# A change to a kernel

A Trainium2 kernel in Tile for eight cores. Each change is traced through the code before it is run; then its result is given, and at the end why.

## The inputs

From the reference program:

~~~python
kernel_name = 'mk_adaln_d1_jaxref_r8_3ce4e8'
_drawn_inputs = setup_float32
def setup_float32(seed: int=0):
    np.random.seed(seed)
    _w = jnp.asarray
    def _L0_attn_setup():
        import jax, jax.numpy as jnp
        import numpy as np
        B, S, D = (4, 256, 128)
        H = 16
        HD = D // H
        key = jax.random.key(0)
        ks = jax.random.split(key, 5)
        x = jax.random.normal(ks[0], (B, S, D), dtype=jnp.float32)
        w_qkv = jax.random.normal(ks[1], (3 * D, D), dtype=jnp.float32) * (1.0 / np.sqrt(D))
        b_qkv = jax.random.normal(ks[2], (3 * D,), dtype=jnp.float32) * 0.01
        w_out = jax.random.normal(ks[3], (D, D), dtype=jnp.float32) * (1.0 / np.sqrt(D))
        b_out = jax.random.normal(ks[4], (D,), dtype=jnp.float32) * 0.01
        return {'x': x, 'w_qkv': w_qkv, 'b_qkv': b_qkv, 'w_out': w_out, 'b_out': b_out}
    _L0_attn_in = _L0_attn_setup()
    def _L0_ffn_setup():
        import jax, jax.numpy as jnp
        import numpy as np
        import math
        DMODEL = 128
        DFF = 512
        NUM_EXPERTS = 8
        TOPK = 2
        CAP_FACTOR = 1.25
        EPS = 1.1920929e-07
        def _trunc_normal(key, shape, fan_in, scale=1.0):
            std = scale * (1.0 / fan_in) ** 0.5
            return jax.random.truncated_normal(key, -2.0, 2.0, shape, jnp.float32) * std
        key = jax.random.key(0)
        ks = jax.random.split(key, 5)
        return {'x': jax.random.normal(ks[0], (2, 256, DMODEL), jnp.float32), 'router_weight': _trunc_normal(ks[1], (NUM_EXPERTS, DMODEL), DMODEL), 'ff_pre_act_weight': _trunc_normal(ks[2], (NUM_EXPERTS, DFF, DMODEL), DMODEL), 'gate_weight': _trunc_normal(ks[3], (NUM_EXPERTS, DFF, DMODEL), DMODEL), 'ff_post_act_weight': _trunc_normal(ks[4], (NUM_EXPERTS, DMODEL, DFF), DFF)}
    _L0_ffn_in = _L0_ffn_setup()
    _L0_c = _w((lambda *s: np.random.randn(*s).astype(np.float32) * 0.05)(4, 128))
    _L0_wmod = _w((lambda *s: np.random.randn(*s).astype(np.float32) * 0.05)(128, 6 * 128) * 128 ** (-0.5))
    _d = {'L0_attn_x': _L0_attn_in['x'], 'L0_attn_w_qkv': _L0_attn_in['w_qkv'], 'L0_attn_b_qkv': _L0_attn_in['b_qkv'], 'L0_attn_w_out': _L0_attn_in['w_out'], 'L0_attn_b_out': _L0_attn_in['b_out'], 'L0_ffn_router_weight': _L0_ffn_in['router_weight'], 'L0_ffn_ff_pre_act_weight': _L0_ffn_in['ff_pre_act_weight'], 'L0_ffn_gate_weight': _L0_ffn_in['gate_weight'], 'L0_ffn_ff_post_act_weight': _L0_ffn_in['ff_post_act_weight'], 'L0_c': _L0_c, 'L0_wmod': _L0_wmod}
    _x0 = _d['L0_attn_x']
    _d['L0_attn_x'] = jax.random.normal(jax.random.fold_in(jax.random.key(0), 1), (4, 1024, 128), dtype=_x0.dtype)
    del _x0
    return _d
def setup_float32(seed=0):
    import zlib
    import numpy as np
    out = dict(_drawn_inputs(seed))
    spreads = {}
    factors = {'L0_attn_b_qkv': 8.0, 'L0_attn_b_out': 8.0}
    for name, (base, spread) in spreads.items():
        noise = np.random.default_rng([zlib.crc32(name.encode()), seed]).standard_normal(out[name].shape)
        drawn = base * np.exp(spread * noise) if base else spread * noise
        out[name] = jnp.asarray(drawn.astype(out[name].dtype))
    for name, factor in factors.items():
        out[name] = (out[name] * factor).astype(out[name].dtype)
    return out
def setup_inputs():
    return {k: jnp.asarray(v).astype(jnp.bfloat16) for k, v in setup_float32(0).items()}
~~~

## The kernel

This version passes the check below.

~~~python
import contextlib
import numpy as np
import ml_dtypes
import concourse.bass as bass
import concourse.tile as tile
from concourse import mybir
from concourse.kernels.custom_comms.mesh import tile_mesh_allgather_device
F32 = mybir.dt.float32
BF = mybir.dt.bfloat16
ALU = mybir.AluOpType
ACTF = mybir.ActivationFunctionType
AX = mybir.AxisListType
GROUPS = [list(range(8))]
ALLC = ("core_a", "core_b", "hbm")
NEG = -1.0e30
CAP = 64
def input_shard_spec():
    return {
        "L0_attn_x": (("core_a", "core_b"), None, None),
        "L0_c": (("core_a", "core_b"), None),
        "L0_ffn_ff_pre_act_weight": (ALLC, None, None),
        "L0_ffn_gate_weight": (ALLC, None, None),
        "L0_ffn_ff_post_act_weight": (ALLC, None, None),
    }
def _consts():
    ident = np.eye(128, dtype=np.float32)
    tri = np.triu(np.ones((128, 128), np.float32), 1)
    iota = np.tile(np.arange(1, CAP + 1, dtype=np.float32)[None, :], (128, 1))
    ones = np.ones((128, 128), np.float32)
    hm = np.zeros((128, 16), np.float32)
    for h in range(16):
        hm[8 * h : 8 * h + 8, h] = 1.0
    shared = np.concatenate([ident, hm, tri, iota, ones], axis=1)
    per = []
    for p in (0, 1):
        k = np.arange(128)[:, None]
        q = np.arange(64)[None, :]
        m = np.where(k < 64, (k <= q), p == 1).astype(np.float32)
        perm = np.roll(np.eye(128, dtype=np.float32), 64 * p, axis=1)
        per.append(np.concatenate([perm, m, m], axis=1))
    return (
        shared.astype(ml_dtypes.bfloat16),
        np.stack(per).astype(ml_dtypes.bfloat16),
    )
def kernel(tc, ins, outs):
    nc = tc.nc
    x_d = ins["L0_attn_x"]
    wqkv_d, bqkv_d = ins["L0_attn_w_qkv"], ins["L0_attn_b_qkv"]
    wo_d, bo_d = ins["L0_attn_w_out"], ins["L0_attn_b_out"]
    rw_d = ins["L0_ffn_router_weight"]
    wpre_d, wgate_d, wpost_d = (
        ins["L0_ffn_ff_pre_act_weight"],
        ins["L0_ffn_gate_weight"],
        ins["L0_ffn_ff_post_act_weight"],
    )
    c_d, wmod_d = ins["L0_c"], ins["L0_wmod"]
    out_d = outs[0]
    shared_np, per_np = _consts()
    cs_d = nc.inline_tensor(shared_np, name="cshared")
    cm_d = nc.inline_tensor(per_np, name="cper")
    with (
        contextlib.ExitStack() as stack,
        tc.tile_pool(name="const", bufs=1) as cp,
        tc.tile_pool(name="work", bufs=2) as wp,
        tc.tile_pool(name="small", bufs=3) as sp,
        tc.tile_pool(name="pp", bufs=4) as ppool,
        tc.tile_pool(name="psS", bufs=2, space=bass.MemoryType.PSUM) as psS,
        tc.tile_pool(name="psG", bufs=1, space=bass.MemoryType.PSUM) as psG,
        tc.tile_pool(name="psY", bufs=1, space=bass.MemoryType.PSUM) as psY,
        tc.tile_pool(name="psM", bufs=1, space=bass.MemoryType.PSUM) as psM,
    ):
        dum = cp.tile([128, 1], F32, name="dum")
        half = cp.tile([128, 1], F32, name="half")
        xt = cp.tile([128, 8, 128], BF, name="xt")
        xn = x_d[0].rearrange("(j t) d -> t j d", t=128)
        cc_ = cp.tile([128, 1], BF, name="ccol")
        wmod = cp.tile([128, 768], BF, name="wmod")
        cs0 = cp.tile([128, 144], BF, name="cs0")
        cs1 = cp.tile([128, 320], BF, name="cs1")
        ident, hm16 = cs0[:, 0:128], cs0[:, 128:144]
        tri, iota1, ones = cs1[:, 0:128], cs1[:, 128:192], cs1[:, 192:320]
        wq_n = cp.tile([128, 3, 128], BF, name="wq_n")
        bq = cp.tile([128, 4], BF, name="bq")
        cper = cp.tile([128, 256], BF, name="cper")
        perm, mk128 = cper[:, 0:128], cper[:, 128:256]
        we_n = cp.tile([128, 3, 512], BF, name="we_n")
        xv2 = x_d[0].rearrange("(m s h i) d -> s h i m d", s=2, h=2, i=64)
        xo = cp.tile([128, 4, 128], BF, name="xo")
        wo_n = cp.tile([128, 128], BF, name="wo_n")
        rw_n = cp.tile([8, 128], BF, name="rw_n")
        V = cp.tile([128, 8, 16, 9], BF, name="V")
        mine = [cp.tile([128, 128], BF, name=f"mine{i}") for i in range(4)]
        every = [cp.tile([128, 8, 128], BF, name=f"every{i}") for i in range(4)]
        wmine = cp.tile([128, 1536], BF, name="wmine")
        wall = cp.tile([128, 8, 1536], BF, name="wall")
        mhalf = half[:]
        cc = stack.enter_context(tc.collective(replica_groups=GROUPS, shared_outs=[wall[:]] + [t[:] for t in every], sems=5))
        wsem, *osem = cc.sems
        ET = mybir.EngineType
        sched = stack.enter_context(contextlib.ExitStack())
        sched.enter_context(tc.manual_schedule(engines={ET.PE, ET.Activation, ET.DVE, ET.Pool, ET.SP}))
        nc.sync.dma_start(out=xt[:, 0:2], in_=xn[:, 0:2])
        nc.vector.memset(dum[:], 0.0)
        nc.vector.memset(half[:], -0.5)
        wz = cp.tile([128, 512], BF, name="wz")
        nc.vector.memset(wz[:], 0.0)
        def warm(k, n=512):
            wt = psS.tile([128, 2, 512], F32, name="warm", tag="S")
            for _ in range(k):
                nc.tensor.matmul(wt[:, 0, 0:n], lhsT=wz[:, 0:128], rhs=wz[:, 0:n], start=True, stop=True, skip_group_check=True)
        warm(7)
        nc.scalar.activation(dum[:], dum[:], ACTF.Exp)
        nc.scalar.dma_start(out=cc_[:], in_=c_d.rearrange("a p -> p a"))
        nc.sync.dma_start(out=wmod[:], in_=wmod_d[:, :])
        nc.scalar.dma_start(out=cs0[:], in_=cs_d[:, 0:144])
        nc.scalar.dma_start(out=wq_n[:], in_=wqkv_d.rearrange("(k o) d -> o k d", k=3))
        nc.gpsimd.dma_start(out=bq[:, 0:3], in_=bqkv_d.rearrange("(k o) -> o k", k=3))
        par = nc.sync.partition_id() % 2
        nc.sync.dma_start(out=cper[:], in_=cm_d[bass.ds(par, 1)].squeeze(0))
        nc.scalar.dma_start(out=xt[:, 2:4], in_=xn[:, 2:4])
        nc.sync.dma_start(out=xt[:, 4:8], in_=xn[:, 4:8])
        nc.sync.dma_start(out=cs1[:], in_=cs_d[:, 144:464])
        nc.sync.dma_start(
            out=we_n[:, 0].rearrange("p (c d) -> p c d", c=4),
            in_=wgate_d[0].rearrange("(c f) d -> f c d", c=4),
        )
        nc.sync.dma_start(
            out=we_n[:, 1].rearrange("p (c d) -> p c d", c=4),
            in_=wpre_d[0].rearrange("(c f) d -> f c d", c=4),
        )
        nc.sync.dma_start(out=we_n[:, 2], in_=wpost_d[0])
        nc.sync.dma_start(out=wo_n[:], in_=wo_d[:, :])
        nc.sync.dma_start(out=rw_n[:], in_=rw_d[:, :])
        nc.sync.dma_start(out=bq[:, 3:4], in_=bo_d.rearrange("(o k) -> o k", k=1))
        nc.sync.dma_start(out=xo[0:64], in_=xv2[1][bass.ds(par, 1)].squeeze(0))
        nc.sync.dma_start(out=xo[64:128], in_=xv2[0][bass.ds(par, 1)].squeeze(0))
        st = cp.tile([128, 8, 6], F32, name="st1")
        mv = cp.tile([128, 8, 2], F32, name="mv1")
        rstd = cp.tile([128, 8], F32, name="rstd1")
        ve = cp.tile([128, 8], F32, name="ve1")
        xh = cp.tile([128, 8, 128], BF, name="xh")
        hT = cp.tile([128, 8, 128], BF, name="hT")
        QT = cp.tile([128, 512], BF, name="QT")
        KT = cp.tile([128, 1024], BF, name="KT")
        Qb = cp.tile([128, 4, 16, 128], BF, name="Qb")
        wT = cp.tile([128, 3, 128], BF, name="wT")
        mod = cp.tile([128, 8], F32, name="mod")
        oc = cp.tile([128, 2], F32, name="oc")
        qb = cp.tile([128, 2], F32, name="qb")
        gg = cp.tile([128, 2], F32, name="gg")
        hm = cp.tile([128, 16, 128], BF, name="hm_x")
        def gg_chain():
            sgn = sp.tile([128, 2], F32, name="sgn")
            gv = mod[:, 2:6:3]
            nc.vector.tensor_scalar(sgn[:], gv, 0.0, 2.0, ALU.is_ge, ALU.mult)
            nc.vector.tensor_scalar(sgn[:], sgn[:], -1.0, None, ALU.add)
            nc.vector.tensor_tensor(gg[:], gv, sgn[:], ALU.mult)
            nc.vector.scalar_tensor_tensor(gg[:], gg[:], 0.25, sgn[:], ALU.max, ALU.mult)
        def ln_stats(a, b):
            for j in range(a, b):
                nc.vector.bn_stats(st[:, j], xt[:, j])
            for j in range(a, b):
                nc.vector.bn_aggr(mv[:, j], st[:, j])
            nc.vector.tensor_scalar(ve[:, a:b], mv[:, a:b, 1], 1e-5, None, ALU.add)
            nc.gpsimd.tensor_tensor(rstd[:, a:b], ve[:, a:b], mhalf.to_broadcast([128, b - a]), ALU.pow)
        def ln_xh(a, b):
            for j in range(a, b):
                nc.vector.tensor_scalar(xh[:, j], xt[:, j], mv[:, j, 0:1], rstd[:, j : j + 1], ALU.subtract, ALU.mult)
        def perm_mm(tp, a, b):
            for j in range(a, b):
                nc.tensor.matmul(tp[:, (j - a) * 128 : (j - a + 1) * 128], lhsT=xh[:, j], rhs=perm, start=True, stop=True, skip_group_check=True)
        def q_mm(ps, i):
            nc.tensor.matmul(ps[:, 0:64], lhsT=wT[:, 0], rhs=hT[:, 2 * i + 1, 0:64], start=True, stop=True, skip_group_check=True)
            nc.tensor.matmul(ps[:, 64:128], lhsT=wT[:, 0], rhs=hT[:, 2 * i, 0:64], start=True, stop=True, skip_group_check=True)
        def qb_mul(eng, i, a, b):
            eng.tensor_tensor(Qb[:, i, a:b], QT[:, i * 128 : (i + 1) * 128].unsqueeze(1).to_broadcast([128, b - a, 128]), hm[:, a:b], ALU.mult)
        def v_evac(eng, ps, a, b):
            o, n = V[:, a:b, :, 0:8], ps.rearrange("p (j h e) -> p j h e", j=b - a, h=16)
            if eng is nc.scalar:
                eng.activation(o, n, ACTF.Copy)
            else:
                eng.tensor_copy(o, n)
        th = sp.tile([128, 1], F32, name="cth")
        nc.scalar.activation(th[:], cc_[:], ACTF.Tanh, scale=0.5)
        ln_stats(0, 2)
        th2 = sp.tile([128, 1], F32, name="cth2")
        nc.vector.tensor_scalar(th2[:], th[:], 0.5, 0.5, ALU.mult, ALU.add)
        sc = sp.tile([128, 1], BF, name="csil")
        nc.vector.tensor_tensor(sc[:], th2[:], cc_[:], ALU.mult)
        modp = psM.tile([128, 512], F32, name="m", tag="m")
        tpw = psG.tile([128, 1024], BF, name="tpw", tag="g")
        for k in range(6):
            nc.tensor.matmul(modp[:, k : k + 1], lhsT=wmod[:, k * 128 : (k + 1) * 128], rhs=sc[:], start=(k == 0), stop=True, skip_group_check=True)
        warm(1, 256)
        for k in range(3):
            nc.tensor.transpose(tpw[:, k * 128 : (k + 1) * 128], wq_n[:, k, :], ident)
        nc.scalar.activation(hm[:, 0:8], hm16[:, 0:8].unsqueeze(2).to_broadcast([128, 8, 128]), ACTF.Copy)
        nc.scalar.activation(mod[:, 0:6], modp[:, 0:6], ACTF.Copy)
        ln_xh(0, 2)
        nc.vector.tensor_scalar(oc[:], mod[:, 1:5:3], 1.0, None, ALU.add)
        nc.gpsimd.tensor_scalar(qb[:, 0:1], bq[:, 0:1], 8.0 ** -0.5, None, ALU.mult)
        nc.gpsimd.tensor_copy(qb[:, 1:2], bq[:, 1:2])
        ln_stats(2, 4)
        gg_chain()
        nc.scalar.activation(wT[:].rearrange("p a b -> p (a b)"), tpw[:, 0:384], ACTF.Copy)
        Pd = [cp.tile([128, 2, 512], BF, name=f"Pd{n}") for n in range(4)]
        P0 = [cp.tile([128, 2, 512], BF, name=f"P0{n}") for n in range(3)]
        for t in P0:
            nc.gpsimd.memset(t[:, :, 192:256], 0.0)
            nc.gpsimd.memset(t[:, :, 448:512], 0.0)
        nc.gpsimd.memset(V[:, :, :, 8:9], 1.0)
        warm(1, 128)
        ps0 = psS.tile([128, 1024], F32, name="ps0", tag="S")
        ps1 = psS.tile([128, 1024], F32, name="ps1", tag="S")
        perm_mm(ps0, 0, 2)
        nc.scalar.activation(hT[:, 0:2].rearrange("p a b -> p (a b)"), ps0[:, 0:256], ACTF.Identity, bias=mod[:, 0:1], scale=oc[:, 0:1])
        nc.scalar.activation(hm[:, 8:12], hm16[:, 8:12].unsqueeze(2).to_broadcast([128, 4, 128]), ACTF.Copy)
        nc.tensor.matmul(ps1[:, 0:512], lhsT=wz[:, 0:128], rhs=wz[:], start=True, stop=True, skip_group_check=True)
        q_mm(ps1[:, 0:128], 0)
        nc.tensor.matmul(ps1[:, 512:768], lhsT=wT[:, 1], rhs=hT[:, 0:2].rearrange("p a b -> p (a b)"), start=True, stop=True, skip_group_check=True)
        for j in range(2):
            nc.tensor.matmul(ps0[:, 512 + j * 128 : 640 + j * 128], lhsT=hT[:, j], rhs=wT[:, 2], start=True, stop=True, skip_group_check=True)
        nc.scalar.activation(QT[:, 0:128], ps1[:, 0:128], ACTF.Identity, bias=qb[:, 0:1], scale=8.0 ** -0.5)
        nc.vector.tensor_scalar(KT[:, 0:256], ps1[:, 512:768], qb[:, 1:2], None, ALU.add)
        qb_mul(nc.vector, 0, 0, 4)
        nc.scalar.activation(hm[:, 12:16], hm16[:, 12:16].unsqueeze(2).to_broadcast([128, 4, 128]), ACTF.Copy)
        v_evac(nc.scalar, ps0[:, 512:768], 0, 2)
        for z in range(1, 4):
            qb_mul(nc.vector, 0, 4 * z, 4 * z + 4)
        ln_xh(2, 4)
        for t in Pd:
            nc.gpsimd.memset(t[:, :, 448:512], 0.0)
        ln_stats(4, 8)
        woT = cp.tile([128, 136], BF, name="woT")
        rwT = woT[:, 128:136]
        dgs = cp.tile([128, 128], BF, name="dgs")
        gbb = cp.tile([128, 128], F32, name="gbb")
        def prep(a, b, tiles, late):
            n = b - a
            if late:
                ln_xh(a, b)
            ps = psG.tile([128, 512], F32, name="psx", tag="g")
            perm_mm(ps, a, b)
            o = hT[:, a:b].rearrange("p a b -> p (a b)")
            if late:
                yield 1, False, False
                nc.vector.tensor_scalar(o, ps[:, 0 : n * 128], oc[:, 0:1], mod[:, 0:1], ALU.mult, ALU.add)
            else:
                nc.scalar.activation(o, ps[:, 0 : n * 128], ACTF.Identity, bias=mod[:, 0:1], scale=oc[:, 0:1])
            yield 1, late, False
            nt = len(tiles) * 128
            psv = psG.tile([128, 512], F32, name="psv", tag="p")
            psq = psM.tile([128, 512], F32, name="m", tag="m")[:] if late else psv[:, 256:512]
            for t, i in enumerate(tiles):
                q_mm(psq[:, t * 128 : t * 128 + 128], i)
            nc.tensor.matmul(ps[:, 0 : n * 128], lhsT=wT[:, 1], rhs=o, start=True, stop=True, skip_group_check=True)
            for j in range(a, b):
                nc.tensor.matmul(psv[:, (j - a) * 128 : 128 + (j - a) * 128], lhsT=hT[:, j], rhs=wT[:, 2], start=True, stop=True, skip_group_check=True)
            yield 1, False, late
            q0 = tiles[0] * 128
            nc.scalar.activation(QT[:, q0 : q0 + nt], psq[:, 0:nt], ACTF.Identity, bias=qb[:, 0:1], scale=8.0 ** -0.5)
            nc.vector.tensor_scalar(KT[:, a * 128 : b * 128], ps[:, 0 : n * 128], qb[:, 1:2], None, ALU.add)
            if late:
                yield 0, False, False
                add(pool_qb([3]), 4)
            v_evac(nc.vector, psv[:, 0 : n * 128], a, b)
            for z in range(4):
                if late:
                    yield 1, False, False
                qb_mul(nc.vector, tiles[0], 4 * z, 4 * z + 4)
            if not late:
                add(preps[2])
        def pool_qb(tiles):
            for i in tiles:
                for z in range(4):
                    qb_mul(nc.gpsimd, i, 4 * z, 4 * z + 4)
                    yield 2, False, False
        def misc_setup():
            wo_s = cp.tile([128, 128], BF, name="wo_s")
            nc.vector.tensor_scalar(wo_s[:], wo_n[:], gg[:, 0:1], None, ALU.mult)
            dg = cp.tile([128, 128], BF, name="dg")
            nc.vector.tensor_scalar(dg[:], ident, gg[:, 1:2], None, ALU.mult)
            bog = sp.tile([128, 2], F32, name="bog")
            nc.vector.tensor_tensor(bog[:, 0:1], bq[:, 3:4], gg[:, 0:1], ALU.mult)
            yield 1, True, False
            tp = psM.tile([128, 1024], BF, name="m", tag="m")
            nc.tensor.transpose(tp[:, 0:128], wo_s[:], ident)
            nc.tensor.transpose(tp[:, 128:136], rw_n[:], ident[0:8, 0:8])
            yield 1, False, True
            nc.vector.tensor_copy(woT[:], tp[:, 0:136])
            bcp = psM.tile([128, 512], F32, name="m", tag="m")
            nc.tensor.matmul(bcp[:, 0:128], lhsT=ones, rhs=dg[:], start=True, stop=True, skip_group_check=True)
            nc.tensor.matmul(bcp[:, 128:129], lhsT=woT[:, 0:128], rhs=bq[:, 2:3], start=True, stop=True, skip_group_check=True)
            yield 1, False, True
            nc.vector.tensor_tensor(bog[:, 1:2], bog[:, 0:1], bcp[:, 128:129], ALU.add)
            nc.vector.tensor_scalar(dgs[:], ident, bog[:, 1:2], None, ALU.mult)
            nc.vector.tensor_copy(gbb[:], bcp[:, 0:128])
            yield 1, False, False
        def weights():
            for m in range(3):
                yield 0, True, False
                tp = psM.tile([128, 1024], BF, name="m", tag="m")
                for c in range(4):
                    nc.tensor.transpose(tp[:, c * 128 : (c + 1) * 128], we_n[:, m, c * 128 : (c + 1) * 128], ident)
                yield 1, False, True
                nc.vector.tensor_copy(wmine[:, m * 512 : (m + 1) * 512], tp[:, 0:512])
            yield 1, False, False
            cc.remote_dma_broadcast_einops(wall[:], wmine[:], remote_sem=wsem, repeat="R p f -> S p R f")
            cc.wait_inc(wsem, 16, acquire=[wall[:]], expected_ns=9000)
            yield 1, False, False
        ov = out_d.rearrange("b (m s h i) d -> s m i h b d", s=2, h=2, i=64)
        cnt = {"d": 0, "z": 0}
        mk = mk128.unsqueeze(1).to_broadcast([128, 2, 128])
        def tile_units(i):
            out = []
            if i == 0:
                for hh in range(4):
                    pt = P0[cnt["z"] % 3]
                    cnt["z"] += 1
                    pieces = []
                    for bk in range(2):
                        for s in range(2):
                            h = hh * 4 + bk * 2 + s
                            pieces.append((bk, s * 256, h, 0, 0, 128))
                            pieces.append((bk, s * 256 + 128, h, 1, 0, 64))
                    vw = lambda t: t[:].rearrange("p b (s c) -> p b s c", s=2)[:, :, :, 0:192]
                    ms = []
                    for bk in range(2):
                        ms.append((nc.vector, lambda t, bk=bk: t[:, bk].rearrange("p (s c) -> p s c", s=2)[:, :, 64:192], mk))
                    out.append((i, pieces, pt, vw, ms))
                return out
            if i == 1:
                segs = [([0, 1, 2, 3], 0, True)]
            elif i == 2:
                segs = [([0, 1, 2], 0, False), ([3, 4, 5], 128, True)]
            else:
                segs = [([0, 1, 2, 3], 0, False), ([4, 5, 6, 7], 0, True)]
            for hp in range(8):
                for js, off, dg_ in segs:
                    pieces = []
                    for bk in range(2):
                        h = hp * 2 + bk
                        col = off
                        for j in js:
                            w = 64 if j == 2 * i + 1 else 128
                            pieces.append((bk, col, h, j, 0, w))
                            col += w
                    if dg_:
                        pt = Pd[cnt["d"] % 4]
                        cnt["d"] += 1
                        ms = [(nc.vector, lambda t: t[:, :, 320:448], mk)]
                    else:
                        pt = None
                        ms = []
                    vw = lambda t, off=off, col=col: t[:, :, off:col]
                    out.append((i, pieces, pt, vw, ms))
            return out
        def emit_qk(u):
            i, pieces = u[0], u[1]
            S = psS.tile([128, 2, 512], F32, name="Sc", tag="S")
            nc.tensor.matmul(S[:, 0, 0:256], lhsT=wz[:, 0:128], rhs=wz[:, 0:256], start=True, stop=True, skip_group_check=True)
            for (bk, col, h, j, qo, w) in pieces:
                nc.tensor.matmul(
                    S[:, bk, col : col + w],
                    lhsT=KT[:, j * 128 : (j + 1) * 128],
                    rhs=Qb[:, i, h, qo : qo + w],
                    start=True, stop=True, skip_group_check=True,
                )
            return S
        def emit_exp(u, S):
            pt = u[2]
            if pt is None:
                pt = ppool.tile([128, 2, 512], BF, name="Pf")
            nc.scalar.activation(u[3](pt), u[3](S), ACTF.Exp)
            for (eng, sl, m_) in u[4]:
                eng.tensor_tensor(sl(pt), sl(pt), m_, ALU.mult)
            return pt
        def emit_pv(u, pt, y, first):
            for (bk, col, h, j, qo, w) in u[1]:
                nc.tensor.matmul(
                    y[:, h, :], lhsT=pt[:, bk, col : col + 128], rhs=V[:, j, h, :],
                    start=first, stop=True, skip_group_check=True,
                )
                first = False
        def post(i, y):
            rD = sp.tile([128, 16], F32, name="rD")
            nc.vector.reciprocal(rD[:], y[:, :, 8])
            yn = wp.tile([128, 16, 8], BF, name="yn")
            nc.vector.tensor_tensor(yn[:], y[:, :, 0:8], rD[:].unsqueeze(2).to_broadcast([128, 16, 8]), ALU.mult)
            while any(ln["g"] is misc for ln in lanes):
                yield 1, False, False
            yield 0, True, False
            tp = psM.tile([128, 1024], BF, name="m", tag="m")
            nc.tensor.transpose(tp[:, 0:128], yn[:].rearrange("p a b -> p (a b)"), ident)
            if i == 3:
                warm(1)
            yield 1, False, True
            yT = wp.tile([128, 128], BF, name="yT")
            nc.vector.tensor_copy(yT[:], tp[:, 0:128])
            po = psM.tile([128, 512], F32, name="m", tag="m")
            nc.tensor.matmul(po[:, 0:128], lhsT=ones, rhs=dgs[:], start=True, stop=False)
            nc.tensor.matmul(po[:, 0:128], lhsT=yT[:], rhs=woT[:, 0:128], start=False, stop=True)
            if i == 3:
                warm(1)
            yield 1, False, True
            x1 = wp.tile([128, 128], F32, name="x1")
            nc.vector.tensor_tensor(x1[:], xo[:, i], po[:, 0:128], ALU.add)
            st2 = sp.tile([128, 6], F32, name="st2")
            nc.vector.bn_stats(st2[:], x1[:])
            mv2 = sp.tile([128, 2], F32, name="mv2")
            nc.vector.bn_aggr(mv2[:], st2[:])
            ve2 = sp.tile([128, 1], F32, name="ve2")
            nc.vector.tensor_scalar(ve2[:], mv2[:, 1:2], 1e-5, None, ALU.add)
            rs = sp.tile([128, 1], F32, name="rs2")
            nc.gpsimd.tensor_tensor(rs[:], ve2[:], mhalf, ALU.pow)
            if i == 3:
                warm(3)
            yield 1, True, False
            xh2 = wp.tile([128, 128], BF, name="xh2")
            nc.vector.tensor_scalar(xh2[:], x1[:], mv2[:, 0:1], rs[:], ALU.subtract, ALU.mult)
            tp = psM.tile([128, 1024], BF, name="m", tag="m")
            nc.tensor.transpose(tp[:, 0:128], xh2[:], ident)
            if i == 3:
                warm(1)
            yield 1, False, True
            h2T = wp.tile([128, 128], BF, name="h2T")
            nc.vector.tensor_scalar(h2T[:], tp[:, 0:128], oc[:, 1:2], mod[:, 3:4], ALU.mult, ALU.add)
            pl = psM.tile([128, 512], F32, name="m", tag="m")
            nc.tensor.matmul(pl[:, 0:8], lhsT=h2T[:], rhs=rwT, start=True, stop=True)
            if i == 3:
                warm(1)
            yield 1, False, True
            m8 = sp.tile([128, 8], F32, name="m8")
            nc.vector.max(m8[:], pl[:, 0:8])
            M = sp.tile([128, 8], BF, name="M")
            nc.vector.tensor_scalar(M[:], pl[:, 0:8], m8[:, 1:2], None, ALU.is_ge)
            nh = sp.tile([128, 1], F32, name="nh")
            nc.vector.tensor_scalar(nh[:], m8[:, 1:2], -0.5, None, ALU.mult)
            E1 = sp.tile([128, 8], F32, name="E1")
            nc.vector.tensor_scalar(E1[:], pl[:, 0:8], m8[:, 0:1], None, ALU.is_equal)
            pp = psM.tile([128, 512], F32, name="m", tag="m")
            nc.tensor.matmul(pp[:, 0:8], lhsT=tri, rhs=M[:], start=True, stop=True)
            if i == 3:
                warm(1)
            yield 1, False, True
            T = sp.tile([128, 1], F32, name="T")
            nc.scalar.activation(T[:], m8[:, 0:1], ACTF.Tanh, bias=nh[:], scale=0.5)
            pm = sp.tile([128, 8], BF, name="pm")
            nc.vector.scalar_tensor_tensor(pm[:], pp[:, 0:8], 1.0, M[:], ALU.add, ALU.mult)
            P = wp.tile([128, 8, CAP], BF, name="P")
            nc.vector.tensor_tensor(P[:], pm[:].unsqueeze(2).to_broadcast([128, 8, CAP]), iota1.unsqueeze(1).to_broadcast([128, 8, CAP]), ALU.is_equal)
            pg = psM.tile([128, 512], F32, name="m", tag="m")
            nc.tensor.matmul(pg[:], lhsT=xh2[:], rhs=P[:].rearrange("p a b -> p (a b)"), start=True, stop=True)
            w2 = sp.tile([128, 1], F32, name="w2")
            nc.vector.tensor_scalar(w2[:], T[:], -0.5, 0.5, ALU.mult, ALU.add)
            A = sp.tile([128, 8], F32, name="A")
            nc.vector.tensor_scalar(A[:], E1[:], T[:], w2[:], ALU.mult, ALU.add)
            W = sp.tile([128, 8], BF, name="W")
            nc.vector.tensor_tensor(W[:], A[:], M[:], ALU.mult)
            Pw = wp.tile([128, 8, CAP], BF, name="Pw")
            nc.gpsimd.tensor_tensor(Pw[:], P[:], W[:].unsqueeze(2).to_broadcast([128, 8, CAP]), ALU.mult)
            if i == 3:
                warm(1)
            yield 1, False, True
            hG = wp.tile([128, 8, CAP], BF, name="hG")
            nc.scalar.activation(hG[:].rearrange("p a b -> p (a b)"), pg[:], ACTF.Identity, bias=mod[:, 3:4], scale=oc[:, 1:2])
            yield 1, False, False
            acts = []
            gps = {}
            PT = wp.tile([128, 4, 128], BF, name="PT")
            def gp_mm(k):
                if i == 3:
                    gt = psS.tile([128, 2, 512], F32, name="gt", tag="S") if k % 2 else None
                    if gt is not None:
                        gps[k] = (gt[:, 0], gt[:, 1])
                if k not in gps:
                  gps[k] = (
                    psG.tile([128, 512], F32, name="gg_", tag="g")[:],
                    psG.tile([128, 512], F32, name="gp_", tag="p")[:],
                )
                for m in (1, 0) if k and i < 3 else (0, 1):
                    for e in range(2):
                        for c in range(4):
                            o = (c * 2 + e) * CAP
                            nc.tensor.matmul(
                                gps[k][m][:, o : o + CAP],
                                lhsT=wall[:, 2 * k + e, m * 512 + c * 128 : m * 512 + (c + 1) * 128],
                                rhs=hG[:, 2 * k + e], start=True, stop=True, skip_group_check=True,
                            )
            def silu(k):
                g_, p_ = gps[k]
                t = wp.tile([128, 512], BF, name="tanh")
                a = wp.tile([128, 4, 2, CAP], BF, name=f"a{k}")
                acts.append(a)
                af = a[:].rearrange("p a b c -> p (a b c)")
                if i == 3:
                    nc.scalar.activation(t[:], g_, ACTF.Silu)
                    nc.vector.tensor_tensor(af, p_, t[:], ALU.mult)
                    return
                v = wp.tile([128, 512], BF, name="v")
                nc.vector.tensor_scalar(v[:], p_, 0.5, None, ALU.mult)
                nc.scalar.activation(t[:], g_, ACTF.Tanh, scale=0.5)
                u = wp.tile([128, 512], BF, name="u")
                nc.vector.scalar_tensor_tensor(u[:], t[:], 1.0, g_, ALU.add, ALU.mult)
                nc.gpsimd.tensor_tensor(af, v[:], u[:], ALU.mult)
            gp_mm(0)
            yield 1, True, False
            silu(0)
            tp = psM.tile([128, 1024], BF, name="m", tag="m")
            for kk in range(4):
                nc.tensor.transpose(tp[:, kk * 128 : (kk + 1) * 128], Pw[:, 2 * kk : 2 * kk + 2].rearrange("p a b -> p (a b)"), ident)
            gp_mm(1)
            yield 1, False, True
            nc.vector.tensor_copy(PT[:].rearrange("p a b -> p (a b)"), tp[:, 0:512])
            for k in range(1, 4):
                silu(k)
                if k < 3:
                    gp_mm(k + 1)
                yield 1, False, False
            pe_t = psG.tile([128, 512], F32, name="pe", tag="g")
            pe = pe_t[:].rearrange("p (a b) -> p a b", a=4)
            for k in range(4):
                for e in range(2):
                    for c in range(4):
                        nc.tensor.matmul(
                            pe[64 * e : 64 * e + 64, k], lhsT=acts[k][:, c, e],
                            rhs=wall[:, 2 * k + e, 1024 + c * 128 : 1024 + (c + 1) * 128],
                            start=(k == 0 and c == 0), stop=(c == 3), skip_group_check=True,
                        )
            yield 1, False, False
            pf = psG.tile([128, 512], F32, name="pf", tag="p")
            eo = wp.tile([128, 4, 128], BF, name="eo")
            nc.scalar.activation(eo[:], pe, ACTF.Copy)
            for k in range(4):
                nc.tensor.matmul(pf[:, 0:128], lhsT=PT[:, k], rhs=eo[:, k], start=(k == 0), stop=(k == 3))
            yield 1, False, False
            fg = wp.tile([128, 128], F32, name="fg")
            nc.vector.tensor_tensor(fg[:], pf[:, 0:128], gbb[:], ALU.mult)
            nc.vector.tensor_tensor(mine[i][:], x1[:], fg[:], ALU.add)
            yield 1, False, False
            cc.remote_dma_broadcast_einops(every[i][:], mine[i][:], remote_sem=osem[i], repeat="R p f -> S p R f")
            cc.wait_inc(osem[i], 16, acquire=[every[i][:]], expected_ns=3000)
            ev = every[i][:].rearrange("p (b h) d -> p b h d", h=2)
            for s in range(2):
                for hh in range(2):
                    eng = nc.scalar if hh and i == 3 else nc.sync
                    eng.dma_start(out=ov[s, i, :, hh], in_=ev[64 * (1 - s) : 64 * (1 - s) + 64, :, hh])
            yield 1, False, False
        lanes = []
        clock = [0]
        mlock = [None]
        def run_lanes(final=False):
            for ln in list(lanes):
                while ln in lanes and (final or ln["t"] <= clock[0]):
                    if ln["m"] and mlock[0] not in (None, ln["g"]):
                        break
                    try:
                        gap, need, hold_m = next(ln["g"])
                        if hold_m:
                            mlock[0] = ln["g"]
                        elif mlock[0] is ln["g"]:
                            mlock[0] = None
                        ln["t"], ln["m"] = clock[0] + gap, need
                    except StopIteration:
                        lanes.remove(ln)
                        if mlock[0] is ln["g"]:
                            mlock[0] = None
        def add(g, delay=0, first=False):
            lanes.insert(0 if first else len(lanes), {"g": g, "t": clock[0] + delay, "m": False})
        def drain(g):
            while any(ln["g"] is g for ln in lanes):
                run_lanes()
                clock[0] += 1
        preps = {1: prep(2, 4, [1], False), 2: prep(4, 8, [2, 3], True)}
        add(preps[1])
        add(weights())
        misc = misc_setup()
        add(misc, 2)
        units = [u for i in range(4) for u in tile_units(i)]
        N = len(units)
        S = emit_qk(units[0])
        y = None
        pts = {}
        def pv(n):
            nonlocal y
            i = units[n][0]
            first = n == 0 or units[n - 1][0] != i
            if first:
                y = psY.tile([128, 16, 9], F32, name="y")
            emit_pv(units[n], pts.pop(n), y, first)
            if n + 1 == N or units[n + 1][0] != i:
                add(post(i, y), first=True)
        for n, u in enumerate(units):
            if n + 1 < N:
                ni = units[n + 1][0]
                if ni != u[0] and ni in preps:
                    drain(preps[ni])
                Sn = emit_qk(units[n + 1])
            if n:
                pv(n - 1)
            run_lanes()
            clock[0] += 1
            pts[n] = emit_exp(u, S)
            S = Sn
        nc.scalar.activation(dum[:], dum[:], ACTF.Silu)
        pv(N - 1)
        while lanes:
            run_lanes()
            clock[0] += 1
        sched.close()
~~~

## The check

Each version is built for the chip and then run in the instruction-level simulator with its race detector on. The run must end, and the outputs must be finite and agree with the reference within bounds. A version can fail by a data race, a semaphore race, a deadlock, NaN or inf, wrong values, a read of memory that it has not written, or a refusal by the build. The simulator fills memory that was never written with NaN and refuses most reads of bytes that still belong to an earlier tile. Tile gives a tile its slot at its first write; tiles of one tag take their slots in the order in which the code first writes them, while other ready work may be reordered; a deadlock over slots is found when the kernel is built.

## Change 1, to the kernel above

~~~diff
--- before.py
+++ after.py
@@ -230,7 +230,6 @@
         ln_xh(2, 4)
         for t in Pd:
             nc.gpsimd.memset(t[:, :, 448:512], 0.0)
-        ln_stats(4, 8)
         woT = cp.tile([128, 136], BF, name="woT")
         rwT = woT[:, 128:136]
         dgs = cp.tile([128, 128], BF, name="dgs")
@@ -238,15 +237,15 @@
         def prep(a, b, tiles, late):
             n = b - a
             if late:
+                ln_stats(a, b)
+                yield 1, False, False
                 ln_xh(a, b)
             ps = psG.tile([128, 512], F32, name="psx", tag="g")
             perm_mm(ps, a, b)
             o = hT[:, a:b].rearrange("p a b -> p (a b)")
             if late:
                 yield 1, False, False
-                nc.vector.tensor_scalar(o, ps[:, 0 : n * 128], oc[:, 0:1], mod[:, 0:1], ALU.mult, ALU.add)
-            else:
-                nc.scalar.activation(o, ps[:, 0 : n * 128], ACTF.Identity, bias=mod[:, 0:1], scale=oc[:, 0:1])
+            nc.scalar.activation(o, ps[:, 0 : n * 128], ACTF.Identity, bias=mod[:, 0:1], scale=oc[:, 0:1])
             yield 1, late, False
             nt = len(tiles) * 128
             psv = psG.tile([128, 512], F32, name="psv", tag="p")
@@ -260,15 +259,17 @@
             q0 = tiles[0] * 128
             nc.scalar.activation(QT[:, q0 : q0 + nt], psq[:, 0:nt], ACTF.Identity, bias=qb[:, 0:1], scale=8.0 ** -0.5)
             nc.vector.tensor_scalar(KT[:, a * 128 : b * 128], ps[:, 0 : n * 128], qb[:, 1:2], None, ALU.add)
+            v_evac(nc.scalar, psv[:, 0 : n * 128], a, b)
             if late:
-                yield 0, False, False
-                add(pool_qb([3]), 4)
-            v_evac(nc.vector, psv[:, 0 : n * 128], a, b)
-            for z in range(4):
-                if late:
-                    yield 1, False, False
-                qb_mul(nc.vector, tiles[0], 4 * z, 4 * z + 4)
-            if not late:
+                qb_mul(nc.vector, 2, 0, 4)
+                qb_mul(nc.gpsimd, 2, 8, 12)
+                yield 1, False, False
+                qb_mul(nc.vector, 2, 4, 8)
+                qb_mul(nc.gpsimd, 2, 12, 16)
+                add(pool_qb([3]), 3)
+            else:
+                for z in range(4):
+                    qb_mul(nc.vector, tiles[0], 4 * z, 4 * z + 4)
                 add(preps[2])
         def pool_qb(tiles):
             for i in tiles:
@@ -303,7 +304,7 @@
                 for c in range(4):
                     nc.tensor.transpose(tp[:, c * 128 : (c + 1) * 128], we_n[:, m, c * 128 : (c + 1) * 128], ident)
                 yield 1, False, True
-                nc.vector.tensor_copy(wmine[:, m * 512 : (m + 1) * 512], tp[:, 0:512])
+                nc.scalar.activation(wmine[:, m * 512 : (m + 1) * 512], tp[:, 0:512], ACTF.Copy)
             yield 1, False, False
             cc.remote_dma_broadcast_einops(wall[:], wmine[:], remote_sem=wsem, repeat="R p f -> S p R f")
             cc.wait_inc(wsem, 16, acquire=[wall[:]], expected_ns=9000)
@@ -372,9 +373,10 @@
             if pt is None:
                 pt = ppool.tile([128, 2, 512], BF, name="Pf")
             nc.scalar.activation(u[3](pt), u[3](S), ACTF.Exp)
+            return pt
+        def emit_mask(u, pt):
             for (eng, sl, m_) in u[4]:
                 eng.tensor_tensor(sl(pt), sl(pt), m_, ALU.mult)
-            return pt
         def emit_pv(u, pt, y, first):
             for (bk, col, h, j, qo, w) in u[1]:
                 nc.tensor.matmul(
@@ -383,26 +385,32 @@
                 )
                 first = False
         def post(i, y):
+            def mt(dt=F32):
+                if i == 3:
+                    z = psS.tile([128, 1024 if dt == F32 else 2048], dt, name="mS", tag="S")
+                    return z
+                return psM.tile([128, 512 if dt == F32 else 1024], dt, name="m", tag="m")
+            hold = i < 3
             rD = sp.tile([128, 16], F32, name="rD")
             nc.vector.reciprocal(rD[:], y[:, :, 8])
             yn = wp.tile([128, 16, 8], BF, name="yn")
             nc.vector.tensor_tensor(yn[:], y[:, :, 0:8], rD[:].unsqueeze(2).to_broadcast([128, 16, 8]), ALU.mult)
             while any(ln["g"] is misc for ln in lanes):
                 yield 1, False, False
-            yield 0, True, False
-            tp = psM.tile([128, 1024], BF, name="m", tag="m")
+            yield 0, hold, False
+            tp = mt(BF)
             nc.tensor.transpose(tp[:, 0:128], yn[:].rearrange("p a b -> p (a b)"), ident)
             if i == 3:
                 warm(1)
-            yield 1, False, True
+            yield 1, False, hold
             yT = wp.tile([128, 128], BF, name="yT")
             nc.vector.tensor_copy(yT[:], tp[:, 0:128])
-            po = psM.tile([128, 512], F32, name="m", tag="m")
+            po = mt()
             nc.tensor.matmul(po[:, 0:128], lhsT=ones, rhs=dgs[:], start=True, stop=False)
             nc.tensor.matmul(po[:, 0:128], lhsT=yT[:], rhs=woT[:, 0:128], start=False, stop=True)
             if i == 3:
                 warm(1)
-            yield 1, False, True
+            yield 1, False, hold
             x1 = wp.tile([128, 128], F32, name="x1")
             nc.vector.tensor_tensor(x1[:], xo[:, i], po[:, 0:128], ALU.add)
             st2 = sp.tile([128, 6], F32, name="st2")
@@ -415,21 +423,21 @@
             nc.gpsimd.tensor_tensor(rs[:], ve2[:], mhalf, ALU.pow)
             if i == 3:
                 warm(3)
-            yield 1, True, False
+            yield 1, hold, False
             xh2 = wp.tile([128, 128], BF, name="xh2")
             nc.vector.tensor_scalar(xh2[:], x1[:], mv2[:, 0:1], rs[:], ALU.subtract, ALU.mult)
-            tp = psM.tile([128, 1024], BF, name="m", tag="m")
+            tp = mt(BF)
             nc.tensor.transpose(tp[:, 0:128], xh2[:], ident)
             if i == 3:
                 warm(1)
-            yield 1, False, True
+            yield 1, False, hold
             h2T = wp.tile([128, 128], BF, name="h2T")
             nc.vector.tensor_scalar(h2T[:], tp[:, 0:128], oc[:, 1:2], mod[:, 3:4], ALU.mult, ALU.add)
-            pl = psM.tile([128, 512], F32, name="m", tag="m")
+            pl = mt()
             nc.tensor.matmul(pl[:, 0:8], lhsT=h2T[:], rhs=rwT, start=True, stop=True)
             if i == 3:
                 warm(1)
-            yield 1, False, True
+            yield 1, False, hold
             m8 = sp.tile([128, 8], F32, name="m8")
             nc.vector.max(m8[:], pl[:, 0:8])
             M = sp.tile([128, 8], BF, name="M")
@@ -438,19 +446,19 @@
             nc.vector.tensor_scalar(nh[:], m8[:, 1:2], -0.5, None, ALU.mult)
             E1 = sp.tile([128, 8], F32, name="E1")
             nc.vector.tensor_scalar(E1[:], pl[:, 0:8], m8[:, 0:1], None, ALU.is_equal)
-            pp = psM.tile([128, 512], F32, name="m", tag="m")
+            pp = mt()
             nc.tensor.matmul(pp[:, 0:8], lhsT=tri, rhs=M[:], start=True, stop=True)
             if i == 3:
                 warm(1)
-            yield 1, False, True
+            yield 1, False, hold
             T = sp.tile([128, 1], F32, name="T")
             nc.scalar.activation(T[:], m8[:, 0:1], ACTF.Tanh, bias=nh[:], scale=0.5)
             pm = sp.tile([128, 8], BF, name="pm")
             nc.vector.scalar_tensor_tensor(pm[:], pp[:, 0:8], 1.0, M[:], ALU.add, ALU.mult)
             P = wp.tile([128, 8, CAP], BF, name="P")
             nc.vector.tensor_tensor(P[:], pm[:].unsqueeze(2).to_broadcast([128, 8, CAP]), iota1.unsqueeze(1).to_broadcast([128, 8, CAP]), ALU.is_equal)
-            pg = psM.tile([128, 512], F32, name="m", tag="m")
-            nc.tensor.matmul(pg[:], lhsT=xh2[:], rhs=P[:].rearrange("p a b -> p (a b)"), start=True, stop=True)
+            pg = mt()
+            nc.tensor.matmul(pg[:, 0:512], lhsT=xh2[:], rhs=P[:].rearrange("p a b -> p (a b)"), start=True, stop=True)
             w2 = sp.tile([128, 1], F32, name="w2")
             nc.vector.tensor_scalar(w2[:], T[:], -0.5, 0.5, ALU.mult, ALU.add)
             A = sp.tile([128, 8], F32, name="A")
@@ -461,24 +469,27 @@
             nc.gpsimd.tensor_tensor(Pw[:], P[:], W[:].unsqueeze(2).to_broadcast([128, 8, CAP]), ALU.mult)
             if i == 3:
                 warm(1)
-            yield 1, False, True
+            yield 1, False, hold
             hG = wp.tile([128, 8, CAP], BF, name="hG")
-            nc.scalar.activation(hG[:].rearrange("p a b -> p (a b)"), pg[:], ACTF.Identity, bias=mod[:, 3:4], scale=oc[:, 1:2])
-            yield 1, False, False
+            nc.scalar.activation(hG[:].rearrange("p a b -> p (a b)"), pg[:, 0:512], ACTF.Identity, bias=mod[:, 3:4], scale=oc[:, 1:2])
+            tp = mt(BF)
+            for kk in range(4):
+                nc.tensor.transpose(tp[:, kk * 128 : (kk + 1) * 128], Pw[:, 2 * kk : 2 * kk + 2].rearrange("p a b -> p (a b)"), ident)
+            yield 1, False, hold
+            PT = wp.tile([128, 4, 128], BF, name="PT")
+            nc.vector.tensor_copy(PT[:].rearrange("p a b -> p (a b)"), tp[:, 0:512])
             acts = []
             gps = {}
-            PT = wp.tile([128, 4, 128], BF, name="PT")
+            ts = {}
             def gp_mm(k):
                 if i == 3:
-                    gt = psS.tile([128, 2, 512], F32, name="gt", tag="S") if k % 2 else None
-                    if gt is not None:
-                        gps[k] = (gt[:, 0], gt[:, 1])
-                if k not in gps:
-                  gps[k] = (
-                    psG.tile([128, 512], F32, name="gg_", tag="g")[:],
-                    psG.tile([128, 512], F32, name="gp_", tag="p")[:],
-                )
-                for m in (1, 0) if k and i < 3 else (0, 1):
+                    gt = psS.tile([128, 2, 512], F32, name="gt", tag="S")
+                    gps[k] = (gt[:, 0], gt[:, 1])
+                else:
+                    g_ = psM.tile([128, 512], F32, name="m", tag="m") if k % 2 else psG.tile([128, 512], F32, name="gg_", tag="g")
+                    p_ = psG.tile([128, 512], F32, name="gp_", tag="p")
+                    gps[k] = (g_[:], p_[:])
+                for m in (0, 1):
                     for e in range(2):
                         for c in range(4):
                             o = (c * 2 + e) * CAP
@@ -488,38 +499,23 @@
                                 rhs=hG[:, 2 * k + e], start=True, stop=True, skip_group_check=True,
                             )
             def silu(k):
-                g_, p_ = gps[k]
                 t = wp.tile([128, 512], BF, name="tanh")
                 a = wp.tile([128, 4, 2, CAP], BF, name=f"a{k}")
                 acts.append(a)
-                af = a[:].rearrange("p a b c -> p (a b c)")
                 if i == 3:
-                    nc.scalar.activation(t[:], g_, ACTF.Silu)
-                    nc.vector.tensor_tensor(af, p_, t[:], ALU.mult)
+                    nc.scalar.activation(t[:], gps[k][0], ACTF.Silu)
+                    nc.vector.tensor_tensor(a[:].rearrange("p a b c -> p (a b c)"), gps[k][1], t[:], ALU.mult)
                     return
                 v = wp.tile([128, 512], BF, name="v")
-                nc.vector.tensor_scalar(v[:], p_, 0.5, None, ALU.mult)
-                nc.scalar.activation(t[:], g_, ACTF.Tanh, scale=0.5)
+                nc.vector.tensor_scalar(v[:], gps[k][1], 0.5, None, ALU.mult)
+                nc.scalar.activation(t[:], gps[k][0], ACTF.Tanh, scale=0.5)
+                ts[k] = (t, v)
+            def glu(k):
+                t, v = ts[k]
                 u = wp.tile([128, 512], BF, name="u")
-                nc.vector.scalar_tensor_tensor(u[:], t[:], 1.0, g_, ALU.add, ALU.mult)
-                nc.gpsimd.tensor_tensor(af, v[:], u[:], ALU.mult)
-            gp_mm(0)
-            yield 1, True, False
-            silu(0)
-            tp = psM.tile([128, 1024], BF, name="m", tag="m")
-            for kk in range(4):
-                nc.tensor.transpose(tp[:, kk * 128 : (kk + 1) * 128], Pw[:, 2 * kk : 2 * kk + 2].rearrange("p a b -> p (a b)"), ident)
-            gp_mm(1)
-            yield 1, False, True
-            nc.vector.tensor_copy(PT[:].rearrange("p a b -> p (a b)"), tp[:, 0:512])
-            for k in range(1, 4):
-                silu(k)
-                if k < 3:
-                    gp_mm(k + 1)
-                yield 1, False, False
-            pe_t = psG.tile([128, 512], F32, name="pe", tag="g")
-            pe = pe_t[:].rearrange("p (a b) -> p a b", a=4)
-            for k in range(4):
+                nc.vector.scalar_tensor_tensor(u[:], t[:], 1.0, gps[k][0], ALU.add, ALU.mult)
+                nc.gpsimd.tensor_tensor(acts[k][:].rearrange("p a b c -> p (a b c)"), v[:], u[:], ALU.mult)
+            def pe_mm(k):
                 for e in range(2):
                     for c in range(4):
                         nc.tensor.matmul(
@@ -527,10 +523,33 @@
                             rhs=wall[:, 2 * k + e, 1024 + c * 128 : 1024 + (c + 1) * 128],
                             start=(k == 0 and c == 0), stop=(c == 3), skip_group_check=True,
                         )
-            yield 1, False, False
-            pf = psG.tile([128, 512], F32, name="pf", tag="p")
+            gp_mm(0)
+            yield 1, False, hold
+            for k in range(4):
+                if k and i < 3:
+                    glu(k - 1)
+                silu(k)
+                if k < 3:
+                    gp_mm(k + 1)
+                if i < 3 or k == 3:
+                    yield 1, False, hold
+            pe_t = psG.tile([128, 512], F32, name="pe", tag="p")
+            pe = pe_t[:].rearrange("p (a b) -> p a b", a=4)
+            if i < 3:
+                glu(3)
+                pe_mm(0)
+                pe_mm(1)
+                yield 1, False, False
+                pe_mm(2)
+                pe_mm(3)
+            else:
+                for k in range(4):
+                    pe_mm(k)
+            yield 1, False, False
             eo = wp.tile([128, 4, 128], BF, name="eo")
             nc.scalar.activation(eo[:], pe, ACTF.Copy)
+            yield 1, False, False
+            pf = psG.tile([128, 512], F32, name="pf", tag="g")
             for k in range(4):
                 nc.tensor.matmul(pf[:, 0:128], lhsT=PT[:, k], rhs=eo[:, k], start=(k == 0), stop=(k == 3))
             yield 1, False, False
@@ -598,9 +617,10 @@
                 Sn = emit_qk(units[n + 1])
             if n:
                 pv(n - 1)
+            pts[n] = emit_exp(u, S)
             run_lanes()
             clock[0] += 1
-            pts[n] = emit_exp(u, S)
+            emit_mask(u, pts[n])
             S = Sn
         nc.scalar.activation(dum[:], dum[:], ACTF.Silu)
         pv(N - 1)
~~~

### Trace

1. Hunks in order.
   - `ln_stats(4, 8)` moves from the prologue into late `prep` (`st`, `mv`, `ve`, `rstd`).
   - The late hT evacuation moves from DVE to ACT.
   - V evacuation goes to ACT. Tile 2's `qb_mul` splits between DVE and Pool, and `pool_qb` is added at delay 3.
   - The `wmine` copy moves to ACT.
   - `emit_mask` is split from `emit_exp`.
   - `post` gains `mt()`, which uses tag "S" for i=3 and tag "m" otherwise, and `hold`.
   - The Pw transposes come earlier. `gp_mm` uses "m" for odd k when i<3 and "S" always when i=3.
   - `glu` and `pe_mm` are split out. `pe` goes to tag "p" and `pf` to tag "g".
   - In the main loop, exp goes before `run_lanes` and the mask after.

2. PSUM space. psS has 2 slots of 4096 bytes (4 banks), psG has tags g and p (2), psY 1, psM 1, which makes 8. The new `z` is 1024 F32 or 2048 BF, both 4096 bytes, so tag S does not grow. `pg[:, 0:512]` is one bank, as the Trainium skill's PSUM page requires of one matmul output.

3. Do the lanes collide on single-slot tags? The clock is run by hand.
   - Clock 0: prep1 step A; weights transposes m=0 and takes the lock.
   - Clock 1: prep1 B; weights copies and transposes m=1.
   - Clock 2: prep1 C ends and adds prep2; weights transposes m=2; misc emits `wo_s`.
   - Clock 3: weights makes its last copy and releases; misc makes its first `tp` and holds; prep2 emits `ln_stats`.
   - Clock 4: post0 is added and emits `rD`, `yn`; weights broadcasts; misc emits `bcp`; prep2 does `ln_xh` and `perm_mm` into g.
   - Clock 5: misc copies `gbb` and releases; prep2's ACT writes hT.
   - Clock 6: misc ends; prep2 writes g, p and m, and holds.
   - Clock 7: post0 asks for m and is blocked; prep2 evacuates QT, KT and V and releases.
   - Clock 8: post0's first transpose; prep2 finishes and adds `pool_qb` at 11.
   So prep2 has left g and p before any `gp_mm`. Each m tile's readers are emitted before the next m tile.

4. Are tile 2's and 3's operands written before use? For i=2 the slices are 0:4 and 4:8 on DVE, 8:12 and 12:16 on Pool, all 16 heads, emitted by clock 8. The first tile 2 `emit_qk` comes at n=11 (units[12]). `pool_qb([3])` emits at 11, 13, 15 and 17; tile 3's first `emit_qk` is at n=27. QT, hm and Qb are SBUF, legal for Pool.

5. post0 onward, one step per clock: 8 tp, 9 po, 10 x1 (release), 11 xh2, 12 pl, 13 pp, 14 pg, 15 hG and Pw transposes, 16 PT and `gp_mm(0)`, 17–20 the k loop, 21 `pe` with release, 22 the rest of `pe`, 23 eo, 24 pf, 25 mine, 26 broadcast. post1, added at n=12, is blocked on `mlock` until 21 and starts at 22 as it stands first in the list. Its `gp_mm(0)` is at 30, `pe` at 35, `pf` at 38. post2, added at 28, starts at 36 and reaches `gp_mm(0)` at 44. Tags g and p never interleave between these posts. At the release of clock 10, 24 and 38 no other lane takes m: the later post is not yet added or the earlier one is past its m use.

6. Slots inside the k loop for i<3. Clock 17: `silu(0)` reads g0 and p0, then `gp_mm(1)` takes m and p; the former m is `tp`, read by the PT copy at 16. g0 is still live and is not taken. Clock 18: `glu(0)` reads g0, `silu(1)` reads m1 and p1, then `gp_mm(2)` takes g and p. Clock 19: `glu(1)` frees m1 before `gp_mm(3)` takes m. Clock 20: `glu(2)`, `silu(3)` read g2 and p3. Clock 21: `glu(3)` reads m3 while the lock is still held; `pe` takes p, whose last reader was `v` at 20. `pf` takes g at 24, after `glu(2)`. No first write precedes an emitted reader of the slot it needs. The "tanh" and "v" tags have two slots: t2 reuses t0's after `glu(0)`, so those close too.

7. The tail, clock 44: lanes are post3, post2. For i=3 `hold` is False, so post3 never needs or clears `mlock`.
   - Tag S: `tp`, `warm`, `po`, `warm` alternate. Before `po` is written, the `yT` copy of `tp` has been emitted. A warm tile has only PE writers. Step 46's `warm(3)` comes after `x1` has read `po`.
   - At 50 `pg` then `warm`; at 51 hG reads `pg` and the transposes take the warm slot.
   - At 52 PT is copied and `gp_mm(0)` written. At 53 the loop runs silu0, gp1, silu1, gp2, silu2, gp3, silu3; gt2 needs gt0, whose readers are in `silu(0)`.
   - post2 meanwhile: pe 49, eo 51, pf 52, fg 53. post3's `pe` on p is at 54, after eo; its `pf` on g is at 56, after fg.
   - x1, PT, hG and yn in post3 take post1's slots, last read by 39.

8. Accumulation flags. `pe` uses `start=(k == 0 and c == 0)` for each e; e=0 writes partitions 0–63 and e=1 writes 64–127. By the Trainium skill's PSUM page the clear covers a bank over the written quadrants, so the two starts do not disturb each other, and k=1..3 find clear bits in their own columns and overwrite first. The yield between `pe_mm(1)` and `pe_mm(2)` admits only writes to other banks. `pf` in g starts at k=0 and covers columns 0:128, which is all `fg` reads. `po` accumulates over two adjacent matmuls, with `warm` in another slot.

9. Mask order. `emit_exp` writes `pt` at iteration n, `emit_mask` follows `run_lanes` in the same iteration, and `pv(n)` is emitted at n+1, or after the loop for 43. Could a lane read `pt` unmasked? No lane touches P0, Pd or Pf. P0 reuse: exp(3) writes P0[0] at n=3 and pv(0) came at n=1. Columns 448:512 of Pd remain zeroed by the Pool memsets. A single y slot: post reads y in the same iteration as the last pv, ahead of the next y.

10. Operand rules. ACT reads bf16 PSUM for `wmine`, which the PSUM page allows. `glu` has one PSUM input, g, beside SBUF t; Pool's product reads SBUF v and u. The i=3 product has PSUM g half-tile `gps[k][1]` and SBUF t. The ACT hT write takes per-partition `oc` and `mod`, written in the prologue. `ln_stats` in prep2 at clock 3 precedes `ln_xh` at 4, so mv and rstd are ready. V evacuation on ACT for four blocks has j stride 144 = 16·9, the same layout as before.

11. Values. tanh-form silu is 0.5·p·(t+1)·g, unchanged. PT, eo and pf pair the same k. Broadcast order wsem, osem 0 to 3 is identical on every core, with each send ahead of its wait.

12. Weighing. No fault is found. The riskiest new access is odd-k `gp_mm` in the one psM slot, read later by `glu`; it closes on `yield 1, False, hold` keeping the lock until after `glu(3)`. Residual doubt lies in builder behaviour that the lines do not show. The forecast is that it passes.

Verdict before the run: it passes the check (chance of passing: 88 in 100).

### Result

The version passed the check.

## Why change 1 passed

A near version deadlocked:

~~~text
concourse.bass_interp.DeadlockException: Deadlock detected!
Tile gg__1970 (needed by I-1972, InstMatmult from kernel.py::496) is waiting for a slot of tag 'g' of pool 'psG' (bufs=1); all of that tag's slots are held by pf_1940.
If the tiles on a line above must be live at the same time, raise bufs= for their tag or give some of them another tag.
Core 0, ins I-1973, InstMatmult from kernel.py::496 deadlocked waiting for instruction I-1972, InstMatmult from kernel.py::496 to start in instruction I-1973
Core 0, ins I-1974, InstMatmult from kernel.py::496 deadlocked waiting for instruction I-1973, InstMatmult from kernel.py::496 to start in instruction I-1974
[cut]
~~~

From that version to this one:

~~~diff
--- before.py
+++ after.py
@@ -483,5 +483,5 @@
             ts = {}
             def gp_mm(k):
-                if i == 3 and k % 2:
+                if i == 3:
                     gt = psS.tile([128, 2, 512], F32, name="gt", tag="S")
                     gps[k] = (gt[:, 0], gt[:, 1])
~~~

The tightest place is the tail, where post 3 overlaps post 2 without the `mlock` hold. Counting the lanes, post 2 writes `pf` into tag g at clock 52 and emits its reader, `fg`, at 53. Post 3 stands first in the list. At 53 its loop yields only at `k == 3`, so it emits `gp_mm(1)` to `gp_mm(3)` and their `silu` calls before post 2 gets its turn.

In the near version, `if i == 3 and k % 2:` sends even k to the else branch. `gp_mm(0)` takes g at 52, before `pf`. `gp_mm(2)` then wants g at 53 while `pf` still holds it. The message says exactly this: `gg__1970` waits for the one slot of 'g', held by `pf_1940`. Likely closure of the cycle: `silu(2)`'s DVE multiply needs `gp_mm(2)` and stands ahead of `fg` on DVE, which `manual_schedule` keeps in written order.

Here `if i == 3:` puts every k in tag S, two slots. gt2 needs only gt0, whose readers were written in `silu(0)`. Post 3 first touches p at 54 and g at 56, after `eo` at 51 and `fg` at 53.

The deciding rule, from the code and the message: a one-slot tile's last reader must be written before work that waits for its slot and stands ahead of that reader.

The trace in hindsight. The forecast was right. Step 7 decided it: it put post 2's `pf` at 52 and `fg` at 53, and had gt2 wait only on gt0's readers in `silu(0)`. It did not say that even k in tag g would meet `pf`, the collision that the near run shows. Step 12 ranked the odd-k psM tile as riskiest; steps 5 and 6 close that too. A recount of the lane clocks agrees. Step 10 mislabels one operand: `gps[k][1]` is the half that the other branch of `gp_mm` calls `p_`, not g, though its count of one PSUM input holds. The result settles step 12's doubt over builder behaviour for this build. It says nothing about the chip, which was not run.

To carry over. When software-pipelined lanes share a one-slot PSUM tag, list the clock and lane order of each first write and last reader. Check above all a lane that skips the lock and emits several rounds without yielding, since it may ask for a slot before another lane has written the reader that frees it.
